# A change to a kernel

A Trainium2 kernel in Tile for eight cores. Each change is traced through the code before it is run; then its result is given, and at the end why.

## The inputs

From the reference program:

~~~python
kernel_name = 'mk_seq_preln_d1_jaxref_r8_b5619e'
_drawn_inputs = setup_float32
def setup_float32(seed: int=0):
    np.random.seed(seed)
    _w = jnp.asarray
    def _L0_attn_setup():
        import jax, jax.numpy as jnp
        import numpy as np
        NUM_HEADS = 16
        key = jax.random.key(0)
        ks = jax.random.split(key, 9)
        B, S, D = (2, 256, 256)
        scale = 1.0 / np.sqrt(D).astype(np.float32)
        x = jax.random.normal(ks[0], (B, S, D), jnp.float32)
        wq = jax.random.normal(ks[1], (D, D), jnp.float32) * scale
        wk = jax.random.normal(ks[2], (D, D), jnp.float32) * scale
        wv = jax.random.normal(ks[3], (D, D), jnp.float32) * scale
        wo = jax.random.normal(ks[4], (D, D), jnp.float32) * scale
        bq = jax.random.normal(ks[5], (D,), jnp.float32) * 0.02
        bk = jax.random.normal(ks[6], (D,), jnp.float32) * 0.02
        bv = jax.random.normal(ks[7], (D,), jnp.float32) * 0.02
        bo = jax.random.normal(ks[8], (D,), jnp.float32) * 0.02
        return {'x': x, 'wq': wq, 'bq': bq, 'wk': wk, 'bk': bk, 'wv': wv, 'bv': bv, 'wo': wo, 'bo': bo}
    _L0_attn_in = _L0_attn_setup()
    def _L0_ffn_setup():
        import jax, jax.numpy as jnp
        import numpy as np
        NUM_EXPERTS = 64
        TOP_K = 8
        HIDDEN = 256
        INTER = 128
        key = jax.random.key(0)
        k1, k2, k3, k4 = jax.random.split(key, 4)
        scale = 1.0 / np.sqrt(HIDDEN)
        hidden_states = jax.random.normal(k1, (4, 256, HIDDEN), dtype=jnp.float32)
        gate_w = jax.random.normal(k2, (NUM_EXPERTS, HIDDEN), dtype=jnp.float32) * scale
        w13 = jax.random.normal(k3, (NUM_EXPERTS, 2 * INTER, HIDDEN), dtype=jnp.float32) * scale
        w2 = jax.random.normal(k4, (NUM_EXPERTS, HIDDEN, INTER), dtype=jnp.float32) * (1.0 / np.sqrt(INTER))
        return {'hidden_states': hidden_states, 'gate_w': gate_w, 'w13': w13, 'w2': w2}
    _L0_ffn_in = _L0_ffn_setup()
    _d = {'L0_attn_x': _L0_attn_in['x'], 'L0_attn_wq': _L0_attn_in['wq'], 'L0_attn_bq': _L0_attn_in['bq'], 'L0_attn_wk': _L0_attn_in['wk'], 'L0_attn_bk': _L0_attn_in['bk'], 'L0_attn_wv': _L0_attn_in['wv'], 'L0_attn_bv': _L0_attn_in['bv'], 'L0_attn_wo': _L0_attn_in['wo'], 'L0_attn_bo': _L0_attn_in['bo'], 'L0_ffn_gate_w': _L0_ffn_in['gate_w'], 'L0_ffn_w13': _L0_ffn_in['w13'], 'L0_ffn_w2': _L0_ffn_in['w2']}
    _x0 = _d['L0_attn_x']
    _d['L0_attn_x'] = jax.random.normal(jax.random.fold_in(jax.random.key(0), 1), (8, 256, 256), dtype=_x0.dtype)
    del _x0
    return _d
def setup_float32(seed=0):
    import zlib
    import numpy as np
    out = dict(_drawn_inputs(seed))
    spreads = {}
    factors = {'L0_attn_bq': 8.0, 'L0_attn_bk': 8.0, 'L0_attn_bv': 2.694, 'L0_attn_bo': 2.777}
    for name, (base, spread) in spreads.items():
        noise = np.random.default_rng([zlib.crc32(name.encode()), seed]).standard_normal(out[name].shape)
        drawn = base * np.exp(spread * noise) if base else spread * noise
        out[name] = jnp.asarray(drawn.astype(out[name].dtype))
    for name, factor in factors.items():
        out[name] = (out[name] * factor).astype(out[name].dtype)
    return out
def setup_inputs():
    return {k: jnp.asarray(v).astype(jnp.bfloat16) for k, v in setup_float32(0).items()}
~~~

## The kernel

This version passes the check below. Parts that the changes do not touch are left out, as marked.

~~~python
import concourse.bass as bass
import concourse.tile as tile
from concourse import mybir
from concourse.masks import make_identity
from contextlib import ExitStack
ALL = ("core_a", "core_b", "hbm")
GROUPS = [list(range(8))]
BF = mybir.dt.bfloat16
F32 = mybir.dt.float32
I32 = mybir.dt.int32
AF = mybir.ActivationFunctionType
OP = mybir.AluOpType
AX = mybir.AxisListType
ENG = {mybir.EngineType.PE, mybir.EngineType.Activation, mybir.EngineType.DVE}
CAP = 32
OVT = 16
def input_shard_spec():
    return {"L0_attn_x": (ALL, None, None)}
def kernel(tc: tile.TileContext, ins: dict, outs: list) -> None:
    nc = tc.nc
    out = outs[0]
    x_d = ins["L0_attn_x"]
    w13_d = ins["L0_ffn_w13"].ap()
    w2_d = ins["L0_ffn_w2"].ap()
    with ExitStack() as es:
        one = es.enter_context(tc.sbuf_pool(name="one", bufs=1))
        work = es.enter_context(tc.sbuf_pool(name="work", bufs=2))
        hp = es.enter_context(tc.sbuf_pool(name="hp", bufs=8))
        psum = es.enter_context(tc.psum_pool(name="psum", bufs=2))
        def pb_(name, dt=F32, tag="b", bufs=5):
            return psum.tile([128, 512 if dt == F32 else 1024], dt, name=name, tag=tag, bufs=bufs)
        def pl_(name, dt=F32):
            return pb_(name, dt, "l", 2)
        def T(shape, dt, name):
            return one.tile(shape, dt, name=name)
        def vcopy(o, i):
            nc.vector.tensor_copy(o, i)
        def acopy(o, i):
            nc.scalar.copy(out=o, in_=i)
        nc.scalar.preload_act_table_set("natural_log_exp_and_others")
# ... lines 41 to 62 left out
        ident = T([128, 128], BF, "ident")
# ... lines 64 to 66 left out
        ones = T([128, 128], BF, "ones")
# ... lines 68 to 80 left out
        iota1 = T([128, 32], BF, "iota1")
        nc.gpsimd.iota(iota1[:], pattern=[[1, 32]], base=1, channel_multiplier=0, allow_small_or_imprecise_dtypes=True)
        iota4 = T([128, 32, 4], BF, "iota4")
        nc.gpsimd.iota(iota4[:], pattern=[[1, 32], [0, 4]], base=1, channel_multiplier=0, allow_small_or_imprecise_dtypes=True)
        ppid = nc.gpsimd.partition_id()
        selb = T([64, 8, 128], BF, "selb")
        nc.gpsimd.tensor_copy(selb[:], ident[0:64, bass.ds(ppid * 8, 8)].unsqueeze(2).to_broadcast([64, 8, 128]))
        osnd = T([128, 48], BF, "osnd")
        nc.gpsimd.memset(osnd[:], 0.0)
        xn = T([128, 2, 256], BF, "xn")
        xnT = T([128, 2, 256], BF, "xnT")
        wvoT = T([128, 2, 2, 256], BF, "wvoT")
# ... lines 93 to 99 left out
        w13T = T([128, 2, 8, 256], BF, "w13T")
        w2T = T([128, 8, 256], BF, "w2T")
        attn = T([128, 2, 256], BF, "attn")
        attnT = T([128, 2, 256], BF, "attnT")
        def tps(ps, srcs, width=128):
            for i, s in enumerate(srcs):
                nc.tensor.transpose(ps[: s.shape[1], width * i:width * i + s.shape[0]], s,
                                    ident[: s.shape[0], : s.shape[0]])
        def quad(src):
            return [src[:, t, 128 * k:128 * k + 128] for k in range(2) for t in range(2)]
        def transpose_act(src, dst, engs):
            for t in range(2):
                ps = pb_("tp", BF)
                tps(ps, [src[:, t, 128 * k:128 * k + 128] for k in range(2)])
                engs[t](dst[:, :, 128 * t:128 * t + 128], ps[:, 0:256].rearrange("p (k c) -> p k c", k=2))
        heater = psum.tile([128, 512], F32, name="heater", tag="h", bufs=1)
        def heat(n):
            for i in range(n):
                nc.tensor.matmul(heater[:], lhsT=wz[:, 0:128], rhs=wz[:], start=True, stop=True)
        def ln_bn(st, x, t):
            nc.vector.bn_stats(out=st[:, t], in_=x[:, t, :])
        def ln_new():
            return work.tile([128, 2, 6], F32, name="st", tag="st")
        def ln_stats(st):
            mv = work.tile([128, 2, 2], F32, name="mv", tag="mv")
            rs = work.tile([128, 2], F32, name="rs", tag="rs")
# ... lines 126 to 130 left out
        def ln_apply(x, o, mv, rs):
            for t in range(2):
                nc.vector.tensor_scalar(o[:, t, :], x[:, t, :], mv[:, t, 0:1], rs[:, t:t + 1], op0=OP.subtract, op1=OP.mult)
# ... lines 134 to 140 left out
        def proj(g):
            pq = [pl_("pq"), pl_("pk")]
            for w in range(2):
                for k in range(2):
                    nc.tensor.matmul(pq[w][:, 0:256],
                                     lhsT=wqkT[:, w, k, 4 * g:4 * g + 4, :].rearrange("p h d -> p (h d)"),
                                     rhs=xnT[:, k], start=(k == 0), stop=(k == 1))
            nc.vector.tensor_scalar(qkT[:, 0, g], pq[0][:, 0:256], bcol[:, g:g + 1], None, op0=OP.add)
            if g == 0:
                nc.scalar.activation(qkT[:, 1, g], pq[1][:, 0:256], AF.Identity, bias=bcol[:, 4 + g:5 + g])
            else:
                nc.vector.tensor_scalar(qkT[:, 1, g], pq[1][:, 0:256], bcol[:, 4 + g:5 + g], None, op0=OP.add)
        def wvo_prep(w, eng):
            ps = pb_("tpv", BF)
            tps(ps, quad(wvo[:, w]))
            eng(wvoT[:, w].rearrange("p k c -> p (k c)"), ps[:, 0:512])
        def vproj():
            pv = pl_("pv")
            for t in range(2):
                nc.tensor.matmul(pv[:, 256 * t:256 * t + 256], lhsT=ones[0:1, :], rhs=brow[:, 2], start=True, stop=False)
                for k in range(2):
                    nc.tensor.matmul(pv[:, 256 * t:256 * t + 256], lhsT=xnT[:, k, 128 * t:128 * t + 128], rhs=wvoT[:, 0, k],
                                     start=False, stop=(k == 1))
            vcopy(vaug[:, :, :, 0:16], pv[:].rearrange("p (t h d) -> p t h d", t=2, d=16))
        w13b = [(e, g, k) for e in range(8) for k in range(2) for g in range(2)]
        def wprep(i, eng):
            ps = pb_("tpw", BF)
            if i < 4:
                tps(ps, [w13[:, e, g, 128 * k:128 * k + 128] for e, g, k in w13b[8 * i:8 * i + 8]])
                eng(w13T[:, :, 2 * i:2 * i + 2, :].rearrange("p k e c -> p e k c"),
                    ps[:].rearrange("p (e k c) -> p e k c", e=2, k=2))
            elif i < 6:
                i -= 4
                tps(ps, [w2[:, e, t] for e in range(4 * i, 4 * i + 4) for t in range(2)])
                eng(w2T[:, 4 * i:4 * i + 4, :].rearrange("p e c -> p (e c)"), ps[:])
            else:
                tps(ps, [gw[:, 128 * k:128 * k + 128] for k in range(2)], width=64)
                eng(gwT[:].rearrange("p k c -> p (k c)"), ps[:, 0:128])
        def scores(g, js=range(4)):
            for j in js:
                ps = pb_("sc")
                b = 32 * j
                nc.tensor.matmul(ps[:, 0:256], lhsT=qkT[b:b + 32, 1, g, 0:128], rhs=qkT[b:b + 32, 0, g, :],
                                 start=True, stop=True, tile_position=(b, 0))
                nc.tensor.matmul(ps[:, 256:384], lhsT=qkT[b:b + 32, 1, g, 128:256], rhs=qkT[b:b + 32, 0, g, 128:256],
                                 start=True, stop=True, tile_position=(b, 0))
                nc.scalar.activation(pT[:, 4 * g + j, :], ps[:, 0:384], AF.Exp, scale=0.25)
        def masks(g):
            for h0 in (4 * g, 4 * g + 2):
                diag = pT[:, h0:h0 + 2, :].rearrange("p h (b c) -> p h b c", c=128)[:, :, 0::2, :]
                nc.vector.tensor_mul(diag, diag, cmask[:].unsqueeze(1).unsqueeze(1).to_broadcast([128, 2, 2, 128]))
        def pvm(g, po):
            for h in range(4 * g, 4 * g + 4):
                c = 17 * h
                nc.tensor.matmul(po[0][:, c:c + 17], lhsT=pT[:, h, 0:128], rhs=vaug[:, 0, h, :], start=True, stop=True)
                nc.tensor.matmul(po[1][:, c:c + 17], lhsT=pT[:, h, 128:256], rhs=vaug[:, 0, h, :], start=True, stop=False)
                nc.tensor.matmul(po[1][:, c:c + 17], lhsT=pT[:, h, 256:384], rhs=vaug[:, 1, h, :], start=False, stop=True)
        rec = T([128, 2, 16], F32, "rec")
        def finish(po, st, heat_=lambda n: None):
            for t in range(2):
                pr = po[t][:, 0:272].rearrange("p (h d) -> p h d", d=17)
# ... lines 202 to 222 left out
        def check_sums():
            nc.gpsimd.tensor_scalar(good[:, 0], rec[:], 1e-30, None, op0=OP.is_ge)
            nc.gpsimd.tensor_scalar(good[:, 1], rec[:], 1e20, None, op0=OP.is_le)
            pc = pb_("pc")
            nc.tensor.matmul(pc[0:1, 0:64], lhsT=ones[:, 0:1], rhs=good[:].rearrange("p a t h -> p (a t h)"), start=True, stop=True)
            return pc
        call = T([128, 2, 64], BF, "call")
        msk = T([128, 2, 64], BF, "msk")
        posm = T([128, 2, 64], BF, "posm")
# ... lines 232 to 235 left out
        sm = T([128, 2], F32, "sm")
        rc = T([128, 2], F32, "rc")
        te = lambda ap: ap.rearrange("p t e -> p (t e)")
        def route(st, fill=lambda i: None):
            mv, rs = ln_stats(st)
            fill(0)
# ... lines 242 to 259 left out
            for t in range(2):
                nc.scalar.activation(ex[:, t], lg[:, t], AF.Exp, bias=nm[:, t:t + 1], accum_out=sm[:, t:t + 1])
            fill(3)
            nc.vector.tensor_mul(te(posm[:]), ppos[:, 0:128], te(msk[:]))
            nc.gpsimd.tensor_mul(ex[:], ex[:], msk[:])
        def weights():
            nc.vector.reciprocal(rc[:], sm[:])
            nc.vector.tensor_mul(call[:], ex[:], rc[:].unsqueeze(2).to_broadcast([128, 2, 64]))
        with tc.manual_schedule(engines=ENG):
            heat(7)
            pw = []
            for w in range(2):
                ps = pb_("wtp", BF)
                tps(ps, quad(wqk[:, w]))
                pw.append(ps[:, 0:512].rearrange("p (a b) -> p a b", a=4))
            def wevac(w, k, eng):
                eng(wqkT[:, w, k, :, 0:16], pw[w][:, 2 * k:2 * k + 2].rearrange("p t (h d) -> p (t h) d", d=16))
            st = ln_new()
# ... lines 278 to 284 left out
            bias_cols()
            wevac(1, 0, vcopy)
            transpose_act(xn, xnT, [acopy, vcopy])
            wevac(1, 1, acopy)
            proj(0)
            proj(1)
            scores(0)
            proj(2)
            scores(1, (0, 1))
            masks(0)
            wvo_prep(0, vcopy)
            scores(1, (2, 3))
            proj(3)
            scores(2, (0, 1))
            masks(1)
            vproj()
            scores(2, (2, 3))
            scores(3, (0, 1))
            po = [pl_("po0"), pl_("po1")]
            heat(2)
            pvm(0, po)
            masks(2)
            scores(3, (2, 3))
            pvm(1, po)
            heat(2)
            wvo_prep(1, acopy)
            pvm(2, po)
            masks(3)
            wprep(6, acopy)
            heat(2)
            pvm(3, po)
            st = ln_new()
            finish(po, st, heat)
            pc = check_sums()
            def fill(i):
                if i == 0:
                    with nc.allow_low_precision("integer counts"):
                        nc.vector.tensor_reduce(gcnt[:], pc[0:1, 0:64], axis=AX.X, op=OP.add)
                    wprep(0, acopy)
                    wprep(1, acopy)
                    heat(1)
                elif i == 1:
                    heat(1)
                elif i == 2:
                    wprep(2, acopy)
                    heat(3)
                else:
                    wprep(3, acopy)
                    heat(4)
            route(st, fill)
        ngood = nc.values_load(gcnt[0:1, 0:1], min_val=0, max_val=8192)
        with tc.If(ngood < 8192):
            mx = T([128, 2, 4], F32, "mx")
# ... lines 338 to 340 left out
            with tc.For_i(0, 4, 1) as g:
# ... lines 342 to 345 left out
                for j in range(4):
                    b = 32 * j
                    for t in range(2):
                        nk = 128 * (t + 1)
                        ps = pb_("fsc")
                        sc = work.tile([128, 256], F32, name="fs", tag="fs")
# ... lines 352 to 385 left out
            st = ln_new()
            finish(po, st)
            route(st)
        S = T([128, 2, 2, 8, 32, 4], BF, "S")
        Sc = T([128, 2, 2, 8, 32, 4], BF, "Sc")
        ST = T([128, 2, 2, 8, 128], BF, "ST")
        PC = [(t, g) for t in range(2) for g in range(2)]
        snd = {p: T([128, 8, 2, 128], BF, "snd%d%d" % p) for p in PC}
        rcv = {p: T([128, 8, 2, 16, 2, 4], BF, "rcv%d%d" % p) for p in PC}
        ret = {p: T([128, 8, 256], BF, "ret%d%d" % p) for p in PC}
        rr = {p: T([128, 8, 256], BF, "rr%d%d" % p) for p in PC}
        y = T([128, 2, 256], BF, "y")
        every = [T([128, 8, 256], BF, "every%d" % t) for t in range(2)]
        orcv = T([128, 8, 48], BF, "orcv")
        oret = T([128, 8, 2, 16], BF, "oret")
        orr = T([128, 8, 2, 16], BF, "orr")
        A2A = "R P S F -> S P R F"
        AG = "R P F -> S P R F"
        om = T([128, 2, 64], BF, "om")
        cov = T([128, 2, 64], BF, "cov")
        ot = T([128, 2], BF, "ot")
        rkm = T([128, 2], BF, "rkm")
        So = T([128, 2, OVT], BF, "So")
        SoT = T([OVT, 2, 128], BF, "SoT")
        rsd = T([128, 2], BF, "rsd")
        icnt = T([1, 1], I32, "icnt")
        osum = T([128, 32], F32, "osum")
        osb = T([128, 32], BF, "osb")
        orow = T([OVT, 256], BF, "orow")
        with tc.collective(replica_groups=GROUPS, sems=12,
                           shared_outs=[rcv[p][:] for p in PC] + [rr[p][:] for p in PC] + [e[:] for e in every] +
                                       [orcv[:], orr[:]]) as cc:
            def send(i, dst, src, whole=None, **kw):
                inc = cc.remote_dma_broadcast_einops(dst, src, remote_sem=cc.sems[i], **kw)
                cc.wait_inc(cc.sems[i], inc, acquire=[whole if whole is not None else dst])
            def spread(src, t, g):
                return src[:, t].rearrange("p (r g j) -> p g r j", g=2, j=4)[:, g].unsqueeze(2).to_broadcast([128, 8, 32, 4])
            def slots(t, g):
                nc.vector.tensor_tensor(S[:, t, g], spread(posm, t, g), iota4[:].unsqueeze(1).to_broadcast([128, 8, 32, 4]),
                                        op=OP.is_equal)
            def slots_c(t, g):
                nc.vector.tensor_tensor(Sc[:, t, g], S[:, t, g], spread(call, t, g), op=OP.mult)
            def gather(t, g, engs):
                for k in range(2):
                    for h in range(2):
                        ps = pb_("pgx")
                        nc.tensor.matmul(ps[:], lhsT=xn2[:, t, 128 * k:128 * k + 128],
                                         rhs=S[:, t, g, 4 * h:4 * h + 4].rearrange("p r c j -> p (r c j)"), start=True, stop=True)
                        engs[2 * k + h](snd[t, g][:, 4 * h:4 * h + 4, k], ps[:].rearrange("p (r s) -> p r s", r=4))
                send(2 * t + g, rcv[t, g][:].rearrange("p r k a b j -> p r (k a b j)"),
                     snd[t, g][:].rearrange("p r a b -> p r (a b)"), rearrange=A2A)
            def over_rank():
                nc.vector.tensor_scalar(om[:], posm[:], float(CAP), None, op0=OP.is_gt)
                nc.vector.tensor_reduce(ot[:], om[:], axis=AX.X, op=OP.max)
                nc.vector.tensor_mul(cov[:], call[:], om[:])
                prk = pl_("prk")
                nc.tensor.matmul(prk[:, 0:2], lhsT=cmask[:], rhs=ot[:], start=True, stop=False, skip_group_check=True)
                nc.tensor.matmul(prk[:, 1:2], lhsT=ones[:], rhs=ot[:, 0:1], start=False, stop=True, skip_group_check=True)
                nc.vector.tensor_mul(rkm[:], prk[:, 0:2], ot[:])
                nc.vector.tensor_tensor(So[:], rkm[:].unsqueeze(2).to_broadcast([128, 2, OVT]),
                                        iota1[:, 0:OVT].unsqueeze(1).to_broadcast([128, 2, OVT]), op=OP.is_equal)
                nc.vector.tensor_scalar(rsd[:], rkm[:], float(OVT), None, op0=OP.is_gt)
            def over_send():
                pov = pl_("pov")
                for k in range(2):
                    for t in range(2):
                        nc.tensor.matmul(pov[:, OVT * k:OVT * k + OVT], lhsT=xn2[:, t, 128 * k:128 * k + 128], rhs=So[:, t],
                                         start=(t == 0), stop=(t == 1))
                for t in range(2):
                    nc.tensor.matmul(pov[0:64, 32:32 + OVT], lhsT=cov[:, t], rhs=So[:, t], start=(t == 0), stop=(t == 1))
                acopy(osnd[:, 0:32], pov[:, 0:32])
                acopy(osnd[0:64, 32:48], pov[0:64, 32:48])
                send(10, orcv[:], osnd[:], repeat=AG)
            def over_misc():
                pst = pl_("pso", BF)
                for t in range(2):
                    nc.tensor.transpose(pst[0:OVT, 128 * t:128 * t + 128], So[:, t], ident[:])
                vcopy(SoT[:].rearrange("p t c -> p (t c)"), pst[0:OVT, 0:256])
                prs = pl_("prs")
                nc.tensor.matmul(prs[0:1, 0:2], lhsT=ones[:, 0:1], rhs=rsd[:], start=True, stop=True)
                with nc.allow_low_precision("integer counts"):
                    nc.vector.tensor_reduce(icnt[:], prs[0:1, 0:2], axis=AX.X, op=OP.add)
            hts = {}
            def up(t, g):
                for j in range(4):
                    e = 4 * g + j
                    gu = pb_("gu")
                    for o in range(2):
                        for k in range(2):
                            nc.tensor.matmul(gu[:, 256 * o:256 * o + 256], lhsT=w13T[:, k, e, 128 * o:128 * o + 128],
                                             rhs=rcv[t, g][:, :, k, :, :, j].rearrange("p r a b -> p b r a"),
                                             start=(k == 0), stop=(k == 1))
                    sg = hp.tile([128, 256], BF, name="sg", tag="sg", bufs=3)
                    nc.scalar.activation(sg[:], gu[:, 0:256], AF.Silu)
                    hT = hp.tile([128, 2, 128], BF, name="hT", tag="hT")
                    nc.vector.tensor_mul(hT[:].rearrange("p b s -> p (b s)"), sg[:], gu[:, 256:512])
                    hts[t, g, j] = hT
            def down(t, g):
                for q in range(4):
                    ps = pb_("po")
                    for i in range(2):
                        b, j = q // 2, 2 * (q % 2) + i
                        nc.tensor.matmul(ps[:, 256 * i:256 * i + 256], lhsT=hts[t, g, j][:, b], rhs=w2T[:, 4 * g + j],
                                         start=True, stop=True)
                    (vcopy if q % 2 else acopy)(ret[t, g][:, 2 * q:2 * q + 2].rearrange("p a d -> p (a d)"), ps[:])
                send(4 + 2 * t + g, rr[t, g][:].rearrange_multi_partition("(c a) r d -> c a r d", a=8),
                     ret[t, g][:].rearrange_multi_partition("(s c) a d -> s c a d", s=8), whole=rr[t, g][:],
                     rearrange="R S c a d -> S c a R d")
            def stt(t, g, eng):
                ps = pb_("pst", BF)
                for r in range(8):
                    nc.tensor.transpose(ps[:, 128 * r:128 * r + 128], Sc[:, t, g, r].rearrange("p c j -> p (c j)"), ident[:])
                eng(ST[:, t, g].rearrange("p r c -> p (r c)"), ps[:])
            xo = orcv[:, :, 0:32].rearrange("p r (k c) -> p k r c", k=2)
            oh = [T([128, 512], BF, "oh%d" % h) for h in range(2)]
            def over_up(h):
                pg, pu, pcb = pb_("pgo"), pb_("puo"), pb_("pcb")
                for i in range(4):
                    e = 4 * h + i
                    for o, dst in ((0, pg), (128, pu)):
                        for k in range(2):
                            nc.tensor.matmul(dst[:, 128 * i:128 * i + 128], lhsT=w13T[:, k, e, o:o + 128], rhs=xo[:, k],
                                             start=(k == 0), stop=(k == 1))
                    nc.tensor.matmul(pcb[:, 128 * i:128 * i + 128], lhsT=selb[:, e], rhs=orcv[0:64, :, 32:48], start=True, stop=True)
                sg = hp.tile([128, 512], BF, name="sgo", tag="sgo", bufs=2)
                nc.scalar.activation(sg[:], pg[:], AF.Silu)
                nc.vector.tensor_mul(oh[h][:], sg[:], pu[:])
                nc.vector.tensor_mul(oh[h][:], oh[h][:], pcb[:])
            def over_down():
                poo = pl_("poo")
                for k in range(2):
                    for e in range(8):
                        nc.tensor.matmul(poo[:, 128 * k:128 * k + 128], lhsT=w2T[:, e, 128 * k:128 * k + 128],
                                         rhs=oh[e // 4][:, 128 * (e % 4):128 * (e % 4) + 128], start=(e == 0), stop=(e == 7))
                acopy(oret[:].rearrange("p r k c -> p k r c"), poo[:, 0:256].rearrange("p (k r c) -> p k r c", k=2, r=8))
                send(11, orr[:].rearrange("p r k c -> p r (k c)"), oret[:].rearrange("p r k c -> p r (k c)"), rearrange=A2A)
            def over_rows():
                nc.vector.tensor_reduce(osum[:], orr[:].rearrange("p r k c -> p (k c) r"), axis=AX.X, op=OP.add)
                vcopy(osb[:], osum[:])
                pso = pb_("pso2", BF)
                for k in range(2):
                    nc.tensor.transpose(pso[0:OVT, 128 * k:128 * k + 128], osb[:, OVT * k:OVT * k + OVT], ident[:])
                vcopy(orow[:], pso[0:OVT, 0:256])
            accs = {}
            def combine(t, g):
                if g == 0:
                    accs[t] = pl_("acc%d" % t)
                for r in range(8):
                    nc.tensor.matmul(accs[t][:, 0:256], lhsT=ST[:, t, g, r], rhs=rr[t, g][:, r],
                                     start=(g == 0 and r == 0), stop=(t == 1 and g == 1 and r == 7))
            def combine_over(t):
                nc.tensor.matmul(accs[t][:, 0:256], lhsT=SoT[:, t], rhs=orow[:], start=False, stop=(t == 0))
# ... lines 538 to 545 left out
            with tc.manual_schedule(engines=ENG):
                slots(0, 0)
                slots(0, 1)
                gather(0, 0, [acopy, acopy, vcopy, vcopy])
                weights()
                slots(1, 0)
                gather(0, 1, [acopy, acopy, vcopy, acopy])
                slots(1, 1)
                gather(1, 0, [acopy, acopy, vcopy, acopy])
                gather(1, 1, [vcopy, vcopy, acopy, acopy])
                over_rank()
                warm = work.tile([1, 1], F32, name="warm", tag="warm")
                nc.scalar.activation(warm[:], sm[0:1, 0:1], AF.Silu)
                wprep(4, acopy)
                up(0, 0)
                over_send()
                wprep(5, acopy)
                slots_c(0, 0)
                slots_c(0, 1)
                up(0, 1)
                over_misc()
                down(0, 0)
                slots_c(1, 0)
                slots_c(1, 1)
                up(1, 0)
                over_up(0)
                down(0, 1)
                stt(0, 0, acopy)
                stt(0, 1, vcopy)
                over_up(1)
                up(1, 1)
                down(1, 0)
                over_down()
                stt(1, 0, vcopy)
                stt(1, 1, acopy)
                down(1, 1)
            nres = nc.values_load(icnt[0:1, 0:1], min_val=0, max_val=256)
            with tc.If(nres > 0):
                cr = T([128, 2, 64], BF, "cr")
                nc.vector.tensor_mul(cr[:], cov[:], rsd[:].unsqueeze(2).to_broadcast([128, 2, 64]))
                pcs = pb_("pcs")
                nc.tensor.matmul(pcs[0:1, 0:128], lhsT=ones[:, 0:1], rhs=te(cr[:]), start=True, stop=True)
                crow = T([1, 2, 64], F32, "crow")
                ind = T([1, 64], F32, "ind")
                key = T([1, 64], F32, "key")
                rev = T([1, 64], F32, "rev")
                nex = T([1, 1], F32, "nex")
                nexi = T([1, 1], I32, "nexi")
                top = T([1, 8], F32, "top")
                ei = T([1, 1], I32, "ei")
                vcopy(te(crow[:]), pcs[0:1, 0:128])
                nc.gpsimd.iota(rev[:], pattern=[[-1, 64]], base=64, channel_multiplier=0, allow_small_or_imprecise_dtypes=True)
                nc.vector.tensor_tensor(ind[:], crow[:, 0], crow[:, 1], op=OP.add)
                nc.vector.tensor_scalar(ind[:], ind[:], 0.0, None, op0=OP.is_gt)
                nc.vector.tensor_reduce(nex[:], ind[:], axis=AX.X, op=OP.add)
                vcopy(nexi[:], nex[:])
                nc.vector.tensor_mul(key[:], ind[:], rev[:])
                nx = nc.values_load(nexi[0:1, 0:1], min_val=0, max_val=64)
                w13e = T([128, 2, 256], BF, "w13e")
                w2e = T([128, 2, 128], BF, "w2e")
                wT = T([128, 6, 128], BF, "wT")
                ce = T([128, 2, 1], F32, "ce")
                with tc.For_i(0, nx, 1):
                    nc.vector.max(out=top[:], in_=key[:])
                    nc.vector.tensor_scalar(ei[:], top[:, 0:1], -1.0, 64.0, op0=OP.mult, op1=OP.add)
                    nc.vector.tensor_scalar(ind[:], key[:], top[:, 0:1], None, op0=OP.not_equal)
                    nc.vector.tensor_mul(key[:], key[:], ind[:])
                    ev = nc.values_load(ei[0:1, 0:1], min_val=0, max_val=63)
                    nc.sync.dma_start(out=w13e[:], in_=w13_d[bass.ds(ev, 1)].rearrange("e (g p) h -> p (e g) h", p=128))
                    nc.sync.dma_start(out=w2e[:], in_=w2_d[bass.ds(ev, 1)].rearrange("e (t p) i -> p (e t) i", p=128))
                    vcopy(ce[:], cr[:, :, bass.ds(ev, 1)])
                    ps = pb_("ftp", BF)
                    tps(ps, [w13e[:, g, 128 * k:128 * k + 128] for g in range(2) for k in range(2)] + [w2e[:, t] for t in range(2)])
                    vcopy(wT[:].rearrange("p a c -> p (a c)"), ps[:, 0:768])
                    gu = pb_("fgu")
                    for o in range(2):
# ... lines 622 to 624 left out
                    sg = hp.tile([128, 256], BF, name="fsg", tag="sg", bufs=3)
                    nc.scalar.activation(sg[:], gu[:, 0:256], AF.Silu)
                    h = hp.tile([128, 256], BF, name="fh", tag="hT")
# ... lines 628 to 634 left out
            with tc.manual_schedule(engines=ENG):
                combine(0, 0)
                combine(0, 1)
                over_rows()
                combine_over(0)
                result(0)
                combine(1, 0)
                combine_over(1)
                combine(1, 1)
                result(1)
~~~

## The check

Each version is built for the chip and then run in the instruction-level simulator with its race detector on. The run must end, and the outputs must be finite and agree with the reference within bounds. A version can fail by a data race, a semaphore race, a deadlock, NaN or inf, wrong values, a read of memory that it has not written, or a refusal by the build. The simulator fills memory that was never written with NaN and refuses most reads of bytes that still belong to an earlier tile. Tile gives a tile its slot at its first write; tiles of one tag take their slots in the order in which the code first writes them, while other ready work may be reordered; a deadlock over slots is found when the kernel is built. The race detector takes semaphore waits and drains, with what follows from them, as order. Queue order serves between TensorE's matmuls and transposes, except in the row-tile case below; on another engine it does not order a compute instruction's write after an earlier compute instruction's read, whatever the distance. It also counts as data races, when nothing orders them, two engines on one PSUM bank and 32-partition quadrant, reads included; two matmuls from different row tiles of one tiling mode into one bank and quadrant; and two Pool instructions in which different Q7 cores both read or both write the same 16 partitions, the cores being counted from each operand's start partition. A wait on an engine's compute instruction covers its earlier compute instructions. Most reads of SBUF or PSUM bytes last written under another tensor's name are refused, padding included.

## Change 1, to the kernel above

~~~diff
--- before.py
+++ after.py
@@ -13,7 +13,8 @@
 AX = mybir.AxisListType
 ENG = {mybir.EngineType.PE, mybir.EngineType.Activation, mybir.EngineType.DVE}
 CAP = 32
-OVT = 16
+OVT = 32
+KOV = 3
 def input_shard_spec():
     return {"L0_attn_x": (ALL, None, None)}
 def kernel(tc: tile.TileContext, ins: dict, outs: list) -> None:
@@ -82,11 +83,8 @@
         nc.gpsimd.iota(iota1[:], pattern=[[1, 32]], base=1, channel_multiplier=0, allow_small_or_imprecise_dtypes=True)
         iota4 = T([128, 32, 4], BF, "iota4")
         nc.gpsimd.iota(iota4[:], pattern=[[1, 32], [0, 4]], base=1, channel_multiplier=0, allow_small_or_imprecise_dtypes=True)
-        ppid = nc.gpsimd.partition_id()
-        selb = T([64, 8, 128], BF, "selb")
-        nc.gpsimd.tensor_copy(selb[:], ident[0:64, bass.ds(ppid * 8, 8)].unsqueeze(2).to_broadcast([64, 8, 128]))
-        osnd = T([128, 48], BF, "osnd")
-        nc.gpsimd.memset(osnd[:], 0.0)
+        revp = T([1, 64], F32, "revp")
+        nc.gpsimd.iota(revp[:], pattern=[[1, 64]], base=1, channel_multiplier=0, allow_small_or_imprecise_dtypes=True)
         xn = T([128, 2, 256], BF, "xn")
         xnT = T([128, 2, 256], BF, "xnT")
         wvoT = T([128, 2, 2, 256], BF, "wvoT")
@@ -262,6 +260,7 @@
             fill(3)
             nc.vector.tensor_mul(te(posm[:]), ppos[:, 0:128], te(msk[:]))
             nc.gpsimd.tensor_mul(ex[:], ex[:], msk[:])
+        warm = T([1, 1], F32, "warm")
         def weights():
             nc.vector.reciprocal(rc[:], sm[:])
             nc.vector.tensor_mul(call[:], ex[:], rc[:].unsqueeze(2).to_broadcast([128, 2, 64]))
@@ -287,50 +286,51 @@
             transpose_act(xn, xnT, [acopy, vcopy])
             wevac(1, 1, acopy)
             proj(0)
+            scores(0, (0, 1))
             proj(1)
-            scores(0)
+            scores(0, (2, 3))
+            scores(1, (0, 1))
             proj(2)
-            scores(1, (0, 1))
             masks(0)
             wvo_prep(0, vcopy)
             scores(1, (2, 3))
             proj(3)
             scores(2, (0, 1))
             masks(1)
-            vproj()
             scores(2, (2, 3))
             scores(3, (0, 1))
+            vproj()
             po = [pl_("po0"), pl_("po1")]
-            heat(2)
+            wprep(0, vcopy)
             pvm(0, po)
             masks(2)
             scores(3, (2, 3))
             pvm(1, po)
-            heat(2)
+            wprep(1, vcopy)
             wvo_prep(1, acopy)
             pvm(2, po)
             masks(3)
             wprep(6, acopy)
-            heat(2)
+            wprep(2, acopy)
             pvm(3, po)
             st = ln_new()
             finish(po, st, heat)
             pc = check_sums()
+            wprep(3, acopy)
             def fill(i):
                 if i == 0:
                     with nc.allow_low_precision("integer counts"):
                         nc.vector.tensor_reduce(gcnt[:], pc[0:1, 0:64], axis=AX.X, op=OP.add)
-                    wprep(0, acopy)
-                    wprep(1, acopy)
+                    wprep(4, acopy)
+                    wprep(5, acopy)
                     heat(1)
                 elif i == 1:
                     heat(1)
                 elif i == 2:
-                    wprep(2, acopy)
-                    heat(3)
+                    heat(4)
                 else:
-                    wprep(3, acopy)
-                    heat(4)
+                    nc.scalar.activation(warm[:], sm[0:1, 0:1], AF.Silu)
+                    heat(6)
             route(st, fill)
         ngood = nc.values_load(gcnt[0:1, 0:1], min_val=0, max_val=8192)
         with tc.If(ngood < 8192):
@@ -386,6 +386,7 @@
             st = ln_new()
             finish(po, st)
             route(st)
+            nc.scalar.activation(warm[:], sm[0:1, 0:1], AF.Silu)
         S = T([128, 2, 2, 8, 32, 4], BF, "S")
         Sc = T([128, 2, 2, 8, 32, 4], BF, "Sc")
         ST = T([128, 2, 2, 8, 128], BF, "ST")
@@ -396,9 +397,6 @@
         rr = {p: T([128, 8, 256], BF, "rr%d%d" % p) for p in PC}
         y = T([128, 2, 256], BF, "y")
         every = [T([128, 8, 256], BF, "every%d" % t) for t in range(2)]
-        orcv = T([128, 8, 48], BF, "orcv")
-        oret = T([128, 8, 2, 16], BF, "oret")
-        orr = T([128, 8, 2, 16], BF, "orr")
         A2A = "R P S F -> S P R F"
         AG = "R P F -> S P R F"
         om = T([128, 2, 64], BF, "om")
@@ -407,21 +405,29 @@
         rkm = T([128, 2], BF, "rkm")
         So = T([128, 2, OVT], BF, "So")
         SoT = T([OVT, 2, 128], BF, "SoT")
-        rsd = T([128, 2], BF, "rsd")
         icnt = T([1, 1], I32, "icnt")
-        osum = T([128, 32], F32, "osum")
-        osb = T([128, 32], BF, "osb")
+        ind = T([1, 64], F32, "ind")
+        key = T([1, 64], F32, "key")
+        top = T([1, 8], F32, "top")
+        eid = T([1, KOV], I32, "eid")
+        pick = T([1, KOV, 64], BF, "pick")
+        xo = T([128, 2, OVT], BF, "xo")
+        co = T([64, OVT], BF, "co")
+        sel = T([64, KOV, 128], BF, "sel")
+        w13o = [T([128, 2, 256], BF, "w13o%d" % k) for k in range(KOV)]
+        w2o = [T([128, 2, 128], BF, "w2o%d" % k) for k in range(KOV)]
+        woT = [T([128, 6, 128], BF, "woT%d" % k) for k in range(KOV)]
+        oh = T([128, KOV, OVT], BF, "oh")
         orow = T([OVT, 256], BF, "orow")
-        with tc.collective(replica_groups=GROUPS, sems=12,
-                           shared_outs=[rcv[p][:] for p in PC] + [rr[p][:] for p in PC] + [e[:] for e in every] +
-                                       [orcv[:], orr[:]]) as cc:
+        with tc.collective(replica_groups=GROUPS, sems=10,
+                           shared_outs=[rcv[p][:] for p in PC] + [rr[p][:] for p in PC] + [e[:] for e in every]) as cc:
             def send(i, dst, src, whole=None, **kw):
                 inc = cc.remote_dma_broadcast_einops(dst, src, remote_sem=cc.sems[i], **kw)
                 cc.wait_inc(cc.sems[i], inc, acquire=[whole if whole is not None else dst])
             def spread(src, t, g):
                 return src[:, t].rearrange("p (r g j) -> p g r j", g=2, j=4)[:, g].unsqueeze(2).to_broadcast([128, 8, 32, 4])
-            def slots(t, g):
-                nc.vector.tensor_tensor(S[:, t, g], spread(posm, t, g), iota4[:].unsqueeze(1).to_broadcast([128, 8, 32, 4]),
+            def slots(t, g, eng=nc.vector):
+                eng.tensor_tensor(S[:, t, g], spread(posm, t, g), iota4[:].unsqueeze(1).to_broadcast([128, 8, 32, 4]),
                                         op=OP.is_equal)
             def slots_c(t, g):
                 nc.vector.tensor_tensor(Sc[:, t, g], S[:, t, g], spread(call, t, g), op=OP.mult)
@@ -434,37 +440,76 @@
                         engs[2 * k + h](snd[t, g][:, 4 * h:4 * h + 4, k], ps[:].rearrange("p (r s) -> p r s", r=4))
                 send(2 * t + g, rcv[t, g][:].rearrange("p r k a b j -> p r (k a b j)"),
                      snd[t, g][:].rearrange("p r a b -> p r (a b)"), rearrange=A2A)
-            def over_rank():
+            def over_mark():
                 nc.vector.tensor_scalar(om[:], posm[:], float(CAP), None, op0=OP.is_gt)
                 nc.vector.tensor_reduce(ot[:], om[:], axis=AX.X, op=OP.max)
-                nc.vector.tensor_mul(cov[:], call[:], om[:])
-                prk = pl_("prk")
+                nc.gpsimd.tensor_mul(cov[:], call[:], om[:])
+            def over_rank():
+                prk, pcs = pl_("prk"), pl_("pcs")
                 nc.tensor.matmul(prk[:, 0:2], lhsT=cmask[:], rhs=ot[:], start=True, stop=False, skip_group_check=True)
                 nc.tensor.matmul(prk[:, 1:2], lhsT=ones[:], rhs=ot[:, 0:1], start=False, stop=True, skip_group_check=True)
+                nc.tensor.matmul(pcs[0:1, 0:128], lhsT=ones[:, 0:1], rhs=te(om[:]), start=True, stop=True)
+                for t in range(2):
+                    nc.tensor.matmul(pcs[0:1, 128:129], lhsT=ones[:, 0:1], rhs=ot[:, t:t + 1], start=(t == 0), stop=(t == 1))
+                nc.vector.tensor_reduce(ind[:], pcs[0:1, 0:128].rearrange("p (t e) -> p e t", t=2), axis=AX.X, op=OP.add)
                 nc.vector.tensor_mul(rkm[:], prk[:, 0:2], ot[:])
+                nc.vector.scalar_tensor_tensor(key[:], ind[:], 0.0, revp[:], op0=OP.is_gt, op1=OP.mult)
                 nc.vector.tensor_tensor(So[:], rkm[:].unsqueeze(2).to_broadcast([128, 2, OVT]),
                                         iota1[:, 0:OVT].unsqueeze(1).to_broadcast([128, 2, OVT]), op=OP.is_equal)
-                nc.vector.tensor_scalar(rsd[:], rkm[:], float(OVT), None, op0=OP.is_gt)
-            def over_send():
-                pov = pl_("pov")
+                nc.vector.max(out=top[:], in_=key[:])
+                nc.vector.tensor_scalar(eid[:], top[:, 0:KOV], -1.0, 0.0, op0=OP.add, op1=OP.max)
+                nc.vector.tensor_tensor(pick[:], key[:].unsqueeze(1).to_broadcast([1, KOV, 64]),
+                                        top[:, 0:KOV].unsqueeze(2).to_broadcast([1, KOV, 64]), op=OP.is_equal)
+                with nc.allow_low_precision("integer counts"):
+                    nc.vector.scalar_tensor_tensor(icnt[:], pcs[0:1, 128:129], float(OVT), top[:, KOV:KOV + 1],
+                                                   op0=OP.is_gt, op1=OP.add)
+            def over_load():
+                _, evs = nc.values_load_multi_w_load_instructions(eid[:], engines=[mybir.EngineType.SP], min_val=0, max_val=63)
+                for k, ev in enumerate(evs):
+                    nc.sync.dma_start(out=w13o[k][:], in_=w13_d[bass.ds(ev, 1)].rearrange("e (g p) h -> p (e g) h", p=128))
+                    nc.sync.dma_start(out=w2o[k][:], in_=w2_d[bass.ds(ev, 1)].rearrange("e (p t) i -> p (e t) i", t=2))
+            def over_gather():
+                pov, psl = pl_("pov"), pl_("psl")
                 for k in range(2):
                     for t in range(2):
                         nc.tensor.matmul(pov[:, OVT * k:OVT * k + OVT], lhsT=xn2[:, t, 128 * k:128 * k + 128], rhs=So[:, t],
                                          start=(t == 0), stop=(t == 1))
                 for t in range(2):
-                    nc.tensor.matmul(pov[0:64, 32:32 + OVT], lhsT=cov[:, t], rhs=So[:, t], start=(t == 0), stop=(t == 1))
-                acopy(osnd[:, 0:32], pov[:, 0:32])
-                acopy(osnd[0:64, 32:48], pov[0:64, 32:48])
-                send(10, orcv[:], osnd[:], repeat=AG)
+                    nc.tensor.matmul(pov[0:64, 2 * OVT:3 * OVT], lhsT=cov[:, t], rhs=So[:, t], start=(t == 0), stop=(t == 1))
+                for k in range(KOV):
+                    nc.tensor.matmul(psl[0:64, 128 * k:128 * k + 128], lhsT=pick[0:1, k], rhs=ones[0:1, :], start=True, stop=True)
+                acopy(xo[:].rearrange("p k c -> p (k c)"), pov[:, 0:2 * OVT])
+                acopy(co[:], pov[0:64, 2 * OVT:3 * OVT])
+                vcopy(sel[:].rearrange("p k c -> p (k c)"), psl[0:64, 0:128 * KOV])
             def over_misc():
                 pst = pl_("pso", BF)
                 for t in range(2):
                     nc.tensor.transpose(pst[0:OVT, 128 * t:128 * t + 128], So[:, t], ident[:])
                 vcopy(SoT[:].rearrange("p t c -> p (t c)"), pst[0:OVT, 0:256])
-                prs = pl_("prs")
-                nc.tensor.matmul(prs[0:1, 0:2], lhsT=ones[:, 0:1], rhs=rsd[:], start=True, stop=True)
-                with nc.allow_low_precision("integer counts"):
-                    nc.vector.tensor_reduce(icnt[:], prs[0:1, 0:2], axis=AX.X, op=OP.add)
+            def over_w(k, eng):
+                ps = pb_("otp", BF)
+                tps(ps, [w13o[k][:, g, 128 * i:128 * i + 128] for g in range(2) for i in range(2)] + [w2o[k][:, t] for t in range(2)])
+                eng(woT[k][:].rearrange("p a c -> p (a c)"), ps[:, 0:768])
+            def over_up():
+                pgo, puo, pcb = pl_("pgo"), pb_("puo"), pl_("pcb")
+                for k in range(KOV):
+                    for o, dst in ((0, pgo), (1, puo)):
+                        for i in range(2):
+                            nc.tensor.matmul(dst[:, OVT * k:OVT * k + OVT], lhsT=woT[k][:, 2 * o + i], rhs=xo[:, i],
+                                             start=(i == 0), stop=(i == 1))
+                    nc.tensor.matmul(pcb[:, OVT * k:OVT * k + OVT], lhsT=sel[:, k], rhs=co[:], start=True, stop=True)
+                n = KOV * OVT
+                sg = hp.tile([128, n], BF, name="sgo", tag="sgo", bufs=1)
+                nc.scalar.activation(sg[:], pgo[:, 0:n], AF.Silu)
+                ohf = oh[:].rearrange("p k c -> p (k c)")
+                nc.vector.tensor_mul(ohf, sg[:], puo[:, 0:n])
+                nc.vector.tensor_mul(ohf, ohf, pcb[:, 0:n])
+            def over_down():
+                poo = pl_("poo")
+                for k in range(KOV):
+                    nc.tensor.matmul(poo[0:OVT, 0:256], lhsT=oh[:, k], rhs=woT[k][:, 4:6].rearrange("p a c -> p (a c)"),
+                                     start=(k == 0), stop=(k == KOV - 1))
+                acopy(orow[:], poo[0:OVT, 0:256])
             hts = {}
             def up(t, g):
                 for j in range(4):
@@ -487,7 +532,7 @@
                         b, j = q // 2, 2 * (q % 2) + i
                         nc.tensor.matmul(ps[:, 256 * i:256 * i + 256], lhsT=hts[t, g, j][:, b], rhs=w2T[:, 4 * g + j],
                                          start=True, stop=True)
-                    (vcopy if q % 2 else acopy)(ret[t, g][:, 2 * q:2 * q + 2].rearrange("p a d -> p (a d)"), ps[:])
+                    (vcopy if q == 1 else acopy)(ret[t, g][:, 2 * q:2 * q + 2].rearrange("p a d -> p (a d)"), ps[:])
                 send(4 + 2 * t + g, rr[t, g][:].rearrange_multi_partition("(c a) r d -> c a r d", a=8),
                      ret[t, g][:].rearrange_multi_partition("(s c) a d -> s c a d", s=8), whole=rr[t, g][:],
                      rearrange="R S c a d -> S c a R d")
@@ -496,36 +541,6 @@
                 for r in range(8):
                     nc.tensor.transpose(ps[:, 128 * r:128 * r + 128], Sc[:, t, g, r].rearrange("p c j -> p (c j)"), ident[:])
                 eng(ST[:, t, g].rearrange("p r c -> p (r c)"), ps[:])
-            xo = orcv[:, :, 0:32].rearrange("p r (k c) -> p k r c", k=2)
-            oh = [T([128, 512], BF, "oh%d" % h) for h in range(2)]
-            def over_up(h):
-                pg, pu, pcb = pb_("pgo"), pb_("puo"), pb_("pcb")
-                for i in range(4):
-                    e = 4 * h + i
-                    for o, dst in ((0, pg), (128, pu)):
-                        for k in range(2):
-                            nc.tensor.matmul(dst[:, 128 * i:128 * i + 128], lhsT=w13T[:, k, e, o:o + 128], rhs=xo[:, k],
-                                             start=(k == 0), stop=(k == 1))
-                    nc.tensor.matmul(pcb[:, 128 * i:128 * i + 128], lhsT=selb[:, e], rhs=orcv[0:64, :, 32:48], start=True, stop=True)
-                sg = hp.tile([128, 512], BF, name="sgo", tag="sgo", bufs=2)
-                nc.scalar.activation(sg[:], pg[:], AF.Silu)
-                nc.vector.tensor_mul(oh[h][:], sg[:], pu[:])
-                nc.vector.tensor_mul(oh[h][:], oh[h][:], pcb[:])
-            def over_down():
-                poo = pl_("poo")
-                for k in range(2):
-                    for e in range(8):
-                        nc.tensor.matmul(poo[:, 128 * k:128 * k + 128], lhsT=w2T[:, e, 128 * k:128 * k + 128],
-                                         rhs=oh[e // 4][:, 128 * (e % 4):128 * (e % 4) + 128], start=(e == 0), stop=(e == 7))
-                acopy(oret[:].rearrange("p r k c -> p k r c"), poo[:, 0:256].rearrange("p (k r c) -> p k r c", k=2, r=8))
-                send(11, orr[:].rearrange("p r k c -> p r (k c)"), oret[:].rearrange("p r k c -> p r (k c)"), rearrange=A2A)
-            def over_rows():
-                nc.vector.tensor_reduce(osum[:], orr[:].rearrange("p r k c -> p (k c) r"), axis=AX.X, op=OP.add)
-                vcopy(osb[:], osum[:])
-                pso = pb_("pso2", BF)
-                for k in range(2):
-                    nc.tensor.transpose(pso[0:OVT, 128 * k:128 * k + 128], osb[:, OVT * k:OVT * k + OVT], ident[:])
-                vcopy(orow[:], pso[0:OVT, 0:256])
             accs = {}
             def combine(t, g):
                 if g == 0:
@@ -546,74 +561,63 @@
             with tc.manual_schedule(engines=ENG):
                 slots(0, 0)
                 slots(0, 1)
+                slots(1, 1, nc.gpsimd)
+                slots(1, 0)
                 gather(0, 0, [acopy, acopy, vcopy, vcopy])
+                gather(0, 1, [acopy, acopy, vcopy, acopy])
+                gather(1, 0, [vcopy, acopy, vcopy, acopy])
                 weights()
-                slots(1, 0)
-                gather(0, 1, [acopy, acopy, vcopy, acopy])
-                slots(1, 1)
-                gather(1, 0, [acopy, acopy, vcopy, acopy])
-                gather(1, 1, [vcopy, vcopy, acopy, acopy])
+                gather(1, 1, [vcopy, acopy, vcopy, acopy])
+                over_mark()
+                up(0, 0)
                 over_rank()
-                warm = work.tile([1, 1], F32, name="warm", tag="warm")
-                nc.scalar.activation(warm[:], sm[0:1, 0:1], AF.Silu)
-                wprep(4, acopy)
-                up(0, 0)
-                over_send()
-                wprep(5, acopy)
+                over_load()
+                down(0, 0)
                 slots_c(0, 0)
+                up(0, 1)
+                over_gather()
+                over_misc()
+                down(0, 1)
                 slots_c(0, 1)
-                up(0, 1)
-                over_misc()
-                down(0, 0)
+                stt(0, 0, vcopy)
+                up(1, 0)
+                over_w(0, vcopy)
+                down(1, 0)
                 slots_c(1, 0)
+                over_w(1, acopy)
+                over_w(2, vcopy)
+                stt(0, 1, vcopy)
+                up(1, 1)
+                over_up()
+                down(1, 1)
                 slots_c(1, 1)
-                up(1, 0)
-                over_up(0)
-                down(0, 1)
-                stt(0, 0, acopy)
-                stt(0, 1, vcopy)
-                over_up(1)
-                up(1, 1)
-                down(1, 0)
                 over_down()
-                stt(1, 0, vcopy)
-                stt(1, 1, acopy)
-                down(1, 1)
             nres = nc.values_load(icnt[0:1, 0:1], min_val=0, max_val=256)
             with tc.If(nres > 0):
-                cr = T([128, 2, 64], BF, "cr")
-                nc.vector.tensor_mul(cr[:], cov[:], rsd[:].unsqueeze(2).to_broadcast([128, 2, 64]))
-                pcs = pb_("pcs")
-                nc.tensor.matmul(pcs[0:1, 0:128], lhsT=ones[:, 0:1], rhs=te(cr[:]), start=True, stop=True)
-                crow = T([1, 2, 64], F32, "crow")
-                ind = T([1, 64], F32, "ind")
-                key = T([1, 64], F32, "key")
-                rev = T([1, 64], F32, "rev")
+                nc.vector.memset(SoT[:], 0.0)
+                rkey = T([1, 64], F32, "rkey")
                 nex = T([1, 1], F32, "nex")
                 nexi = T([1, 1], I32, "nexi")
-                top = T([1, 8], F32, "top")
+                rtop = T([1, 8], F32, "rtop")
                 ei = T([1, 1], I32, "ei")
-                vcopy(te(crow[:]), pcs[0:1, 0:128])
-                nc.gpsimd.iota(rev[:], pattern=[[-1, 64]], base=64, channel_multiplier=0, allow_small_or_imprecise_dtypes=True)
-                nc.vector.tensor_tensor(ind[:], crow[:, 0], crow[:, 1], op=OP.add)
-                nc.vector.tensor_scalar(ind[:], ind[:], 0.0, None, op0=OP.is_gt)
+                vcopy(rkey[:], key[:])
+                nc.vector.tensor_scalar(ind[:], key[:], 0.0, None, op0=OP.is_gt)
                 nc.vector.tensor_reduce(nex[:], ind[:], axis=AX.X, op=OP.add)
                 vcopy(nexi[:], nex[:])
-                nc.vector.tensor_mul(key[:], ind[:], rev[:])
                 nx = nc.values_load(nexi[0:1, 0:1], min_val=0, max_val=64)
                 w13e = T([128, 2, 256], BF, "w13e")
                 w2e = T([128, 2, 128], BF, "w2e")
                 wT = T([128, 6, 128], BF, "wT")
                 ce = T([128, 2, 1], F32, "ce")
                 with tc.For_i(0, nx, 1):
-                    nc.vector.max(out=top[:], in_=key[:])
-                    nc.vector.tensor_scalar(ei[:], top[:, 0:1], -1.0, 64.0, op0=OP.mult, op1=OP.add)
-                    nc.vector.tensor_scalar(ind[:], key[:], top[:, 0:1], None, op0=OP.not_equal)
-                    nc.vector.tensor_mul(key[:], key[:], ind[:])
+                    nc.vector.max(out=rtop[:], in_=rkey[:])
+                    nc.vector.tensor_scalar(ei[:], rtop[:, 0:1], -1.0, None, op0=OP.add)
+                    nc.vector.tensor_scalar(ind[:], rkey[:], rtop[:, 0:1], None, op0=OP.not_equal)
+                    nc.vector.tensor_mul(rkey[:], rkey[:], ind[:])
                     ev = nc.values_load(ei[0:1, 0:1], min_val=0, max_val=63)
                     nc.sync.dma_start(out=w13e[:], in_=w13_d[bass.ds(ev, 1)].rearrange("e (g p) h -> p (e g) h", p=128))
                     nc.sync.dma_start(out=w2e[:], in_=w2_d[bass.ds(ev, 1)].rearrange("e (t p) i -> p (e t) i", p=128))
-                    vcopy(ce[:], cr[:, :, bass.ds(ev, 1)])
+                    vcopy(ce[:], cov[:, :, bass.ds(ev, 1)])
                     ps = pb_("ftp", BF)
                     tps(ps, [w13e[:, g, 128 * k:128 * k + 128] for g in range(2) for k in range(2)] + [w2e[:, t] for t in range(2)])
                     vcopy(wT[:].rearrange("p a c -> p (a c)"), ps[:, 0:768])
@@ -635,9 +639,10 @@
             with tc.manual_schedule(engines=ENG):
                 combine(0, 0)
                 combine(0, 1)
-                over_rows()
                 combine_over(0)
                 result(0)
+                stt(1, 0, acopy)
+                stt(1, 1, acopy)
                 combine(1, 0)
                 combine_over(1)
                 combine(1, 1)
~~~

### Trace

1. Hunks in order.
- `OVT` 16→32, new `KOV = 3`; `selb`, `ppid`, `osnd` go, `revp` [1,64] comes.
- `warm` becomes a `one` tile. Prologue: `scores`, `vproj` and `wprep` are reordered, touching tags `b` (5) and `l` (2); Silu warm-ups move into `fill(3)` and the fallback.
- `orcv`, `oret`, `orr`, `rsd`, `osum`, `osb` go; `ind`, `key`, `top`, `eid`, `pick`, `xo`, `co`, `sel`, `w13o`, `w2o`, `woT`, `oh` come. Semaphores go 12→10.
- `slots` takes an engine. The overflow path becomes local: `over_mark`, `over_rank`, `over_load`, `over_gather`, `over_w`, `over_up`, `over_down`.
- The main schedule is reordered. The residue branch clears `SoT` and uses `rkey`, `rtop`, `cov`. `stt(1, *)` moves into the last schedule.

2. Semaphores. Prints use `send(2 * t + g` (0..3) and `send(4 + 2 * t + g` (4..7). Sends 10 and 11 go with `over_send` and the old `over_down`; their waits guarded only `orcv` and `orr`, which no printed line still reads. `result` is left out; indices 8 and 9 remain for the two `every` tiles. Nothing printed exceeds 9.

3. Prologue order. `masks(0)` needs `pT` heads 0..3, written by `scores(0, (0, 1))` and `scores(0, (2, 3))`, both earlier. `scores(1, ...)` needs `proj(1)`, which precedes it. `vproj` needs `wvo_prep(0)` and writes `vaug` before `pvm(0, po)`. On tag `l`, the sequence is pq/pk of `proj(3)`, pv, po0, po1: po1 takes pv's slot after `vcopy(vaug...)`, earlier in program order. No cycle.

4. Could `pc` block tag `b`? After `pc`, `wprep(3, acopy)` takes one slot, and `fill(0)` reads `pc` before its own two `wprep` calls. Five slots cover that unless the hidden lines hold several; `ln_stats` is partly left out, though its printed tiles come from `work`. The order holds.

5. `warm` in `fill(3)` reads `sm[0:1, 0:1]`, written by the Exp with `accum_out` just above. This is a read after write on one engine, ordered by a generated semaphore. The fallback's second write follows `route(st)`. `warm` is written, never read.

6. `slots(1, 1, nc.gpsimd)`: `posm`, `iota4` and `S` are all SBUF, start at partition 0, and so each Q7 core keeps to its own 16 partitions. `posm` comes from VectorE and `gather(1, 1)` reads `S[:, 1, 1]` on TensorE; both are tracked tile dependencies. The same holds for `cov` on GpSimd: `call` from `weights()` and `om` from `over_mark` precede it. No PSUM operand reaches GpSimd.

7. `over_rank`, run with numbers. `om` is 0/1; `pcs[0:1, 0:128]` counts overflows per (t, e), and column 128 counts overflowed tokens over two matmuls. The `start` on column 128 clears the bank's bits but, by the Trainium skill's PSUM page, not the data, so columns 0..127 stay. `key = (ind > 0) * (e + 1)`, because `revp` has base 1. Suppose experts 5 and 40 overflow: `top` = 41, 6, 0, 0, ...; `eid` = 40, 5, 0 through `max 0.0`. All lie within 0..63.

8. Does a zero `top` corrupt `pick`? For k = 2, `pick` is 1 wherever `key` is 0, that is, on all 62 quiet experts. `sel` sums `co` over them, and `co` = `cov`ᵀ·`So`, where `cov` is `call * om`, zero in those columns. So `pcb` is 0 there, and expert 0's finite weights are multiplied by zero.

9. `icnt` = (tokens > 32) + `top[3]`. It is zero exactly when at most 32 tokens and 3 experts overflow, and at most 65 otherwise, below 256. One PSUM input (`pcs`) and one SBUF input make the instruction legal; the integer output sits in `allow_low_precision`.

10. `over_gather` shapes: `pov` columns 0..63 hold x, 64..95 hold coefficients; `psl` uses 3·128 = 384 columns. Each group finishes before the next `start` in its bank. `xo`, `co` and `sel` are wholly written before `over_up`. Tag `l`: prk/pcs are last read by `rkm` and `icnt`; pov/psl by the copies; pso waits on pov's `acopy`; then pgo/pcb, poo, and the accumulators. Each wait is on an earlier instruction.

11. `over_up`: `tps` order is g-major, so `woT[2 * o + i]` is gate (o=0) or up (o=1), hidden block i, agreeing with `xo[:, i]`. `pgo`, `puo` and `pcb` are separate banks, so interleaved groups do not clear each other. 96 columns feed `oh` [128,3,32]. `sgo` has one tile in one slot. `over_down`: `oh[:, k]` gives 32 output partitions, 256 columns accumulated over k=0..2, copied to `orow` [32,256]. `combine_over` reads `SoT` [32,2,128] and `orow`, 32 rows each.

12. `w2o` is loaded with `"e (p t) i -> p (e t) i"`, so block t column p is hidden 2p+t, whereas the residue branch's `w2e` uses `(t p)`. Is `orow` then permuted against `accs`? The old overflow used `w2T`, whose order comes from the load of `w2`, left out; `result` and the residue's ending are also left out. Two rows per partition give 512-byte runs, and if `w2` is loaded likewise, `orow` matches `rr`. The printed lines do not decide it. The grouping `(e t)` merges a size-one e whose stride does not chain with t; that too is undecided by anything printed.

13. `over_load`: `eid` is written by VectorE, read into SP registers, and both DMAs issue on `nc.sync`, the engine holding the values. `over_w` transposes wait for DMA completion; 768 bf16 columns are 1536 bytes, inside a bank.

14. `hT` slots: `up(0, 0)` takes four, `down(0, 0)` releases them, and later pairs alternate: never above eight. `sg` turns over per j.

15. Residue branch: `memset(SoT)` removes the local contribution, then the loop handles every overflowing expert with `cov`, so nothing is counted twice; `orow` is finite, so 0·`orow` is 0. `nx` counts nonzero `rkey`; `rtop - 1` is never negative inside the loop.

16. `stt(1, *)` after the `If` reads `Sc[:, 1, *]`, written by both `slots_c(1, *)` calls earlier, and fills `ST` before `combine(1, 0)`.

17. Space: the weights add 9216 bytes and smaller tiles about 2 KiB; `selb`, the old `oh`, `sgo` and the exchange buffers free about 8 KiB. Growth is under 3 KiB.

18. Weighing. No printed line shows a race, a cycle or a stale read. The riskiest new access is the `pick` match on zero `top`, closed by `nc.gpsimd.tensor_mul(cov[:], call[:], om[:])`. What remains open is the column order of `w2o`, which would give wrong values if the hidden load is `(t p)`. The forecast is a pass.

Verdict before the run: it passes the check (chance of passing: 70 in 100).

### Result

The version was refused by the build.

~~~text
AssertionError: tensor_tensor on nc.gpsimd: is_equal with in0 dt.bfloat16, in1 dt.bfloat16 and out dt.bfloat16 has no Pool-engine datapath: with a floating-point out the Pool engine runs only pow, or add, subtract and mult on floating-point inputs (neuron-cc: NCC_IBIR766 "the Pool engine only supports pow/add/subtract/mult for float TensorTensor", or NCC_IXCG966 / NCC_IXCG083 when in0 is a 32- or 64-bit integer); use nc.vector.tensor_tensor
~~~

## Trying a fix

The message refuses a `tensor_tensor` on `nc.gpsimd` whose op is `is_equal`, with both inputs and the output bf16: with a floating-point output, Pool runs only pow, or add, subtract and mult on floating-point inputs. Change 1 gave `slots` an `eng` parameter and called `slots(1, 1, nc.gpsimd)`. That sends the comparison of `posm` with `iota4` into `S`, all three `BF`, to Pool. Step 6 checked memory, cores and dependencies there, but not the operation. The comparison needs an engine that has it, and the message names `nc.vector.tensor_tensor`; the parameter's default is `nc.vector`, so dropping the argument at the one call suffices. The other new Pool elementwise operation, `nc.gpsimd.tensor_mul(cov[:], call[:], om[:])`, is a bf16 multiply and stays. The Pool comparisons in `check_sums` are `tensor_scalar` and were in the passing kernel.

~~~diff
--- before.py
+++ after.py
@@ -562,5 +562,5 @@
                 slots(0, 0)
                 slots(0, 1)
-                slots(1, 1, nc.gpsimd)
+                slots(1, 1)
                 slots(1, 0)
                 gather(0, 0, [acopy, acopy, vcopy, vcopy])
~~~

All four `slots` calls now compare on VectorE, as in the passing kernel, and `S[:, 1, 1]` is still written before `gather(1, 1)` and `slots_c(1, 1)`. No tile, slot or byte is added. The refusal may have hidden a later fault: the `(p t)` view of `w2o`, whose grouping `(e t)` does not chain and whose column order rests on a left-out load, or the new register loads inside the manual schedule. A pass is likelier than not. Chance of passing: 73 in 100.

The patched version passed the check.

The run confirms that running all four `slots` calls on VectorE clears the refusal and that no later fault stops the check; the `w2o` load and the register loads named in the forecast pass unchanged. The patched version was not run on a chip. The patch cures the fault, since the refused Pool comparison is gone. It gives up the move of one comparison to Pool; the rest of the change stays.

## Why change 1 failed

The rule that decides the case comes from the build's message: on the Pool engine a tensor_tensor with a floating-point output has only pow, or add, subtract and mult on floating-point inputs. Before the change `slots` named `nc.vector` outright, so its comparison could not reach Pool; the new `eng` parameter removed that protection.

On a chip. The build refuses this version, so no program exists and nothing reaches a chip.

The trace in hindsight. Step 6 fell short: what it says of memory, cores and dependencies holds, but it left out the deciding question, whether Pool has the operation with these dtypes. The printed code gave reason to ask. Before the change, `nc.gpsimd` serves for `tensor_mul` and for the `tensor_scalar` comparisons in `check_sums`, while every printed tensor_tensor with `OP.is_equal` sits on `nc.vector`.

Step 18 consequently named the `pick` match as the riskiest new access, although the new pairing of engine and operation was riskier. Of the two questions that step 12 left open, the build accepts the grouping `(e t)`, and the column order of `w2o` brought no wrong value that the check caught: the patched version leaves that load alone and passes.

Step 9's "at most 65 otherwise" is loose: the token term adds at most 1 and `top[3]` at most 61, so 62 bounds it, still below 256.

To carry over. When a change moves a tensor_tensor from VectorE to GpSimd, check the operation together with its input and output dtypes against what the Pool engine runs: with a floating-point output that is pow, or add, subtract and mult on floating-point inputs, so a tensor_tensor comparison with such an output stays on VectorE.
